# A change to a kernel

A Trainium2 kernel in raw Bass. Each change is traced through the code before it is run; then its result is given, and at the end why.

## The kernel

This version passes the check below.

~~~python
from contextlib import ExitStack
import numpy as np
import concourse.bass as bass
from concourse import mybir
F32 = mybir.dt.float32
I32 = mybir.dt.int32
ALU = mybir.AluOpType
ACT = mybir.ActivationFunctionType
P = 128
FIELDS = 26
VECS = FIELDS + 1
SLOT = 32
PER_MM = P // SLOT
QS = P // PER_MM
TILES_PER_CHUNK = 2
FGROUP = 4
GROUPS = [list(range(f, min(f + FGROUP, VECS))) for f in range(0, VECS, FGROUP)]
BANK = 512
PAIRS = FIELDS * VECS // 2
OFFSET = [f * FIELDS - f * (f - 1) // 2 for f in range(FIELDS)]
GRAM_Q = 8
def dlrm_tower(nc, x, ids, tables, w1, b1, w2, b2, w3, y):
    B, D = x.shape
    T = B // P
    CHUNKS = T // TILES_PER_CHUNK
    H1, H2 = w1.shape[1], w2.shape[1]
    M1, M2 = H1 // P, H2 // P
    NCOL = TILES_PER_CHUNK * P
    SQ = TILES_PER_CHUNK * QS
    PAIR_CHUNKS = [(c, min(P, PAIRS - c)) for c in range(0, PAIRS, P)]
    K1 = len(PAIR_CHUNKS) + 1
    x_v = x.rearrange("(p t) d -> p t d", t=T)
    ids_v = ids.rearrange("(p t) f -> p t f", t=T)
    y_v = y.rearrange("(p t) o -> p (t o)", t=T)
    with ExitStack() as ctx:
        def sb(name, shape, dt=F32):
            return ctx.enter_context(nc.sbuf_tensor(name, shape, dt))
        def ps(name, shape):
            return ctx.enter_context(nc.psum_tensor(name, shape, F32))
        def sem(name):
            return ctx.enter_context(nc.semaphore(name))
        idx = [sb(f"idx{s}", [P, FIELDS], I32) for s in range(2)]
        rows = [sb(f"rows{s}", [P, VECS, D]) for s in range(2)]
        vecs = [sb(f"vecs{s}", [P, QS, PER_MM, SLOT]) for s in range(2)]
        gram = sb("gram", [P, FIELDS, TILES_PER_CHUNK, QS])
        inter = sb("inter", [SQ, PER_MM, PAIRS])
        pairsT = sb("pairsT", [P, len(PAIR_CHUNKS), NCOL])
        denseT = sb("denseT", [P, NCOL])
        hid1 = sb("hid1", [P, M1, NCOL])
        hid2 = sb("hid2", [P, M2, NCOL])
        w1_sb = sb("w1_sb", [P, K1, H1])
        w2_sb = sb("w2_sb", [P, M1, H2])
        w3_sb = sb("w3_sb", [P, M2])
        b1_sb = sb("b1_sb", [P, M1])
        b2_sb = sb("b2_sb", [P, M2])
        y_sb = sb("y_sb", [P, T])
        ident = sb("ident", [P, P])
        tr_ps = [ps(f"tr_ps{b}", [P, FGROUP, P]) for b in range(2)]
        gram_ps = [ps(f"gram_ps{b}", [P, 2, BANK]) for b in range(2)]
        tower_ps = [ps(f"tower_ps{b}", [P, BANK]) for b in range(2)]
        weights_loaded = sem("weights_loaded")
        idx_loaded = [sem(f"idx_loaded{s}") for s in range(2)]
        rows_loaded = [[sem(f"rows_loaded{s}_{g}") for g in range(len(GROUPS))] for s in range(2)]
        dense_loaded = [sem(f"dense_loaded{s}") for s in range(2)]
        rows_free = [sem(f"rows_free{s}") for s in range(2)]
        ident_zeroed = sem("ident_zeroed")
        ident_ready = sem("ident_ready")
        pads_ready = sem("pads_ready")
        tr_ready = sem("tr_ready")
        tr_evac = [sem(f"tr_evac{b}") for b in range(2)]
        gram_ready = sem("gram_ready")
        gram_evac = [sem(f"gram_evac{b}") for b in range(2)]
        tower_ready = sem("tower_ready")
        tower_evac = [sem(f"tower_evac{b}") for b in range(2)]
        y_stored = sem("y_stored")
        pool_gate = sem("pool_gate")
        pe_gate = sem("pe_gate")
        NG = len(GROUPS)
        TRS = TILES_PER_CHUNK * NG
        TR_USES = TRS // 2
        GR = QS // GRAM_Q
        GRS = TILES_PER_CHUNK * GR
        ZGROUPS = [list(range(f, min(f + FGROUP, FIELDS))) for f in range(0, FIELDS, FGROUP)]
        N_Z = len(ZGROUPS)
        N_P = len(PAIR_CHUNKS)
        AT_P = N_Z
        AT_1 = AT_P + N_P
        AT_2 = AT_1 + M1
        AT_3 = AT_2 + M2
        USES = AT_3 + TILES_PER_CHUNK
        assert USES % 2 == 0 and TRS % 2 == 0 and GRS % 2 == 0
        block = ctx.enter_context(nc.Block())
        @block.sync
        def _(sp):
            with sp.Fori(0, CHUNKS) as i:
                for s in range(TILES_PER_CHUNK):
                    sp.wait_ge(rows_free[s], i + 1)
                    sp.dma_start(idx[s][:], ids_v[:, bass.ds(i * TILES_PER_CHUNK + s, 1), :]
                                 .rearrange("p a f -> p (a f)")).then_inc(idx_loaded[s], 16)
                    sp.dma_start(rows[s][:, FIELDS, :], x_v[:, bass.ds(i * TILES_PER_CHUNK + s, 1), :]
                                 .rearrange("p a d -> p (a d)")).then_inc(dense_loaded[s], 16)
            for b in range(2):
                sp.wait_ge(tower_evac[b], CHUNKS * USES // 2 + 1)
            sp.dma_start(y_v, y_sb[:]).then_inc(y_stored, 16)
            sp.wait_ge(y_stored, 16)
        @block.gpsimd
        def _(pool):
            pool.memset(ident[:], 0.0).then_inc(ident_zeroed, 1)
            pool.wait_ge(ident_zeroed, 1)
            pool.affine_select(out=ident[:], in_=ident[:], compare_op=ALU.not_equal, fill=1.0, base=0,
                               pattern=[[-1, P]], channel_multiplier=1).then_inc(ident_ready, 1)
            for s in range(2):
                pool.memset(vecs[s][:], 0.0).then_inc(pads_ready, 1)
            with pool.Fori(0, CHUNKS) as i:
                for s in range(TILES_PER_CHUNK):
                    pool.wait_ge(rows_free[s], i + 1)
                    pool.wait_ge(idx_loaded[s], 16 * i + 16)
                    pool.sem_inc(pool_gate)
                    for g, group in enumerate(GROUPS):
                        for f in group:
                            if f < FIELDS:
                                pool.indirect_dma_start(
                                    out=rows[s][:, f, :], out_offset=None, in_=tables[f][:, :],
                                    in_offset=bass.IndirectOffsetOnAxis(ap=idx[s][:, f:f + 1], axis=0),
                                ).then_inc(rows_loaded[s][g], 16)
        @block.tensor
        def _(pe):
            for s in range(2):
                pe.sem_inc(rows_free[s])
            pe.wait_ge(ident_ready, 1)
            pe.wait_ge(weights_loaded, 16 * 7)
            with pe.Fori(0, CHUNKS) as i:
                for s in range(TILES_PER_CHUNK):
                    for g, group in enumerate(GROUPS):
                        n = s * NG + g
                        pe.wait_ge(rows_loaded[s][g], 16 * len([f for f in group if f < FIELDS]) * (i + 1))
                        if group[-1] == FIELDS:
                            pe.wait_ge(dense_loaded[s], 16 * (i + 1))
                        pe.wait_ge(tr_evac[n % 2], TR_USES * i + n // 2 + 1)
                        for k, f in enumerate(group):
                            last = nc.tensor.transpose(tr_ps[n % 2][:, k, :], rows[s][:, f, :], ident[:])
                        last.then_inc(tr_ready, 1)
                    for b in range(2):
                        pe.wait_ge(tr_evac[b], TR_USES * i + ((s + 1) * NG + 1 - b) // 2 + 1)
                    for r in range(GR):
                        n = s * GR + r
                        pe.wait_ge(gram_evac[n % 2], 2 * (GRS // 2 * i + n // 2 + 1))
                        for k in range(GRAM_Q):
                            q = r * GRAM_Q + k
                            o = gram_ps[n % 2][:, k // 4, (k % 4) * PER_MM * FIELDS:(k % 4 + 1) * PER_MM * FIELDS]
                            last = nc.tensor.matmul(o, vecs[s][:, q, :, :].rearrange("p j f -> p (j f)"),
                                                    vecs[s][:, q, :, 0:FIELDS], start=True, stop=True)
                            if q == 0:
                                last.then_inc(rows_free[s], 1)
                        last.then_inc(gram_ready, 1)
                for b in range(2):
                    pe.wait_ge(gram_evac[b], 2 * (GRS // 2 * (i + 1) + 1))
                def bank(n):
                    pe.wait_ge(tower_evac[n % 2], USES // 2 * i + n // 2 + 1)
                    return tower_ps[n % 2]
                def before(n):
                    for b in range(2):
                        pe.wait_ge(tower_evac[b], USES // 2 * i + (n + 1 - b) // 2 + 1)
                for n, group in enumerate(ZGROUPS):
                    o = bank(n)
                    pe.sem_inc(pe_gate)
                    for k, f in enumerate(group):
                        last = nc.tensor.transpose(o[0:SQ, k * P:(k + 1) * P],
                                                   gram[:, f, :, :].rearrange("p s q -> p (s q)"), ident[:])
                    last.then_inc(tower_ready, 1)
                before(AT_P)
                for c, (at, size) in enumerate(PAIR_CHUNKS):
                    o = bank(AT_P + c)
                    pe.sem_inc(pe_gate)
                    for j in range(PER_MM):
                        last = nc.tensor.transpose(o[0:size, j * SQ:(j + 1) * SQ], inter[:, j, at:at + size],
                                                   ident[0:SQ, 0:SQ])
                    last.then_inc(tower_ready, 1)
                before(AT_1)
                for m in range(M1):
                    o = bank(AT_1 + m)
                    for c, (at, size) in enumerate(PAIR_CHUNKS):
                        nc.tensor.matmul(o[:, 0:NCOL], w1_sb[0:size, c, m * P:(m + 1) * P], pairsT[0:size, c, :],
                                         start=c == 0, stop=False)
                    nc.tensor.matmul(o[:, 0:NCOL], w1_sb[:, K1 - 1, m * P:(m + 1) * P],
                                     denseT[:],
                                     start=False, stop=True).then_inc(tower_ready, 1)
                before(AT_2)
                for m in range(M2):
                    o = bank(AT_2 + m)
                    for c in range(M1):
                        last = nc.tensor.matmul(o[:, 0:NCOL], w2_sb[:, c, m * P:(m + 1) * P], hid1[:, c, :],
                                                start=c == 0, stop=c == M1 - 1)
                    last.then_inc(tower_ready, 1)
                before(AT_3)
                for s in range(TILES_PER_CHUNK):
                    o = bank(AT_3 + s)
                    for c in range(M2):
                        last = nc.tensor.matmul(o[:, 0:1], hid2[:, c, s * P:(s + 1) * P], w3_sb[:, c:c + 1],
                                                start=c == 0, stop=c == M2 - 1)
                    last.then_inc(tower_ready, 1)
        def evacuate(eng, copy, relu, mine, i):
            def tr(n):
                s, g = divmod(n, NG)
                group = GROUPS[g]
                eng.wait_ge(tr_ready, TRS * i + n + 1)
                out = vecs[s][:, :, :, group[0]:group[0] + len(group)].rearrange("p q j f -> p f j q")
                src = tr_ps[n % 2][:, 0:len(group), :].rearrange("p f (j q) -> p f j q", j=PER_MM)
                if group[-1] == FIELDS:
                    copy(denseT[:, s * P:(s + 1) * P], tr_ps[n % 2][:, len(group) - 1, :])
                copy(out, src).then_inc(tr_evac[n % 2], 1)
            for s in range(TILES_PER_CHUNK):
                for g in range(NG):
                    if (s * NG + g) % 2 == mine:
                        tr(s * NG + g)
                for r in range(GR):
                    n = s * GR + r
                    eng.wait_ge(gram_ready, GRS * i + n + 1)
                    for j in (2 * mine, 2 * mine + 1):
                        quad = slice(j * SLOT, (j + 1) * SLOT)
                        src = gram_ps[n % 2][quad, :, 0:4 * PER_MM * FIELDS].rearrange(
                            "p b (k j f) -> p b k j f", k=4, j=PER_MM)[:, :, :, j, :]
                        out = gram[quad, :, s, r * GRAM_Q:(r + 1) * GRAM_Q].rearrange(
                            "p f (b k) -> p b k f", b=2)
                        last = copy(out, src)
                    last.then_inc(gram_evac[n % 2], 1)
            for n in range(USES):
                if n % 2 != mine:
                    continue
                eng.wait_ge(tower_ready, USES * i + n + 1)
                o = tower_ps[n % 2]
                if n < AT_P:
                    for k, f in enumerate(ZGROUPS[n]):
                        src = o[0:SQ, k * P:(k + 1) * P].rearrange("p (j f) -> p j f", j=PER_MM)
                        last = copy(inter[:, :, OFFSET[f]:OFFSET[f] + FIELDS - f], src[:, :, f + 1:VECS])
                elif n < AT_1:
                    size = PAIR_CHUNKS[n - AT_P][1]
                    out = pairsT[0:size, n - AT_P, :].rearrange("p (s j q) -> p j s q", s=TILES_PER_CHUNK, j=PER_MM)
                    last = copy(out, o[0:size, 0:NCOL].rearrange("p (j s q) -> p j s q", j=PER_MM, s=TILES_PER_CHUNK))
                elif n < AT_2:
                    m = n - AT_1
                    last = relu(hid1[:, m, :], o[:, 0:NCOL], b1_sb[:, m:m + 1])
                elif n < AT_3:
                    m = n - AT_2
                    last = relu(hid2[:, m, :], o[:, 0:NCOL], b2_sb[:, m:m + 1])
                else:
                    last = copy(y_sb[:, bass.ds(i * TILES_PER_CHUNK + n - AT_3, 1)], o[:, 0:1])
                last.then_inc(tower_evac[n % 2], 1)
        @block.vector
        def _(dve):
            dve.wait_ge(weights_loaded, 16 * 7)
            dve.wait_ge(pads_ready, 2)
            def copy(o, a):
                return nc.vector.tensor_copy(o, a)
            def relu(o, a, bias):
                return nc.vector.tensor_scalar(o, a, bias, 0.0, ALU.add, ALU.max)
            for evac in (tr_evac[0], gram_evac[0], gram_evac[1], tower_evac[0]):
                dve.sem_inc(evac)
            with dve.Fori(0, CHUNKS) as i:
                evacuate(dve, copy, relu, 0, i)
        @block.scalar
        def _(act):
            full = PAIRS // P
            act.dma_start(w1_sb[:, 0:full, :], w1[0:full * P, :].rearrange("(c p) n -> p c n", p=P)).then_inc(weights_loaded, 16)
            act.dma_start(w1_sb[0:PAIRS - full * P, full, :], w1[full * P:PAIRS, :]).then_inc(weights_loaded, 16)
            act.dma_start(w1_sb[:, K1 - 1, :], w1[PAIRS:PAIRS + D, :]).then_inc(weights_loaded, 16)
            act.dma_start(w2_sb[:], w2.rearrange("(c p) n -> p c n", p=P)).then_inc(weights_loaded, 16)
            with nc.allow_non_contiguous_dma(reason="biases and W_top3 one value per partition"):
                act.dma_start(w3_sb[:], w3.rearrange("(c p) o -> p (c o)", p=P)).then_inc(weights_loaded, 16)
                act.dma_start(b1_sb[:], b1.rearrange("(c p) -> p c", p=P)).then_inc(weights_loaded, 16)
                act.dma_start(b2_sb[:], b2.rearrange("(c p) -> p c", p=P)).then_inc(weights_loaded, 16)
            act.wait_ge(weights_loaded, 16 * 7)
            act.wait_ge(pads_ready, 2)
            def copy(o, a):
                return nc.scalar.activation(o, a, ACT.Copy)
            def relu(o, a, bias):
                return nc.scalar.activation(o, a, ACT.Relu, bias=bias)
            for evac in (tr_evac[1], gram_evac[0], gram_evac[1], tower_evac[1]):
                act.sem_inc(evac)
            with act.Fori(0, CHUNKS) as i:
                evacuate(act, copy, relu, 1, i)
def kernel(**inputs):
    import numpy as _np
    import concourse.bacc as _bacc
    from concourse import mybir as _mybir
    from concourse.bass_utils import run_bass_kernel_spmd as _run
    nc = _bacc.Bacc("TRN2", target_bir_lowering=False, num_devices=1)
    arrays, aps = {}, {}
    for name, a in inputs.items():
        a = _np.ascontiguousarray(a)
        arrays[f"in_{name}"] = a
        aps[name] = nc.dram_tensor(f"in_{name}", a.shape, _mybir.dt.from_np(a.dtype), kind="ExternalInput").ap()
    y = nc.dram_tensor("out_y", (inputs["ids"].shape[0], 1), _mybir.dt.float32, kind="ExternalOutput").ap()
    dlrm_tower(nc, aps["r_dense_x"], aps["ids"], [aps[f"tbl_{f}"] for f in range(FIELDS)],
               aps["W_top1"], aps["b_top1"], aps["W_top2"], aps["b_top2"], aps["W_top3"], y)
    return _run(nc, [arrays], core_ids=[0]).results[0]["out_y"]
~~~

## The check

Each version is built for the chip and then run in the instruction-level simulator with its race detector on. The run must end, and the outputs must be finite and agree with the reference within bounds. A version can fail by a data race, a semaphore race, a deadlock, NaN or inf, wrong values, a read of memory that it has not written, or a refusal by the build. The simulator fills memory that was never written with NaN and refuses most reads of bytes that still belong to an earlier tile.

## Change 1, to the kernel above

~~~diff
--- before.py
+++ after.py
@@ -3,6 +3,7 @@
 import concourse.bass as bass
 from concourse import mybir
 F32 = mybir.dt.float32
+F32R = mybir.dt.float32r
 I32 = mybir.dt.int32
 ALU = mybir.AluOpType
 ACT = mybir.ActivationFunctionType
@@ -14,12 +15,15 @@
 QS = P // PER_MM
 TILES_PER_CHUNK = 2
 FGROUP = 4
-GROUPS = [list(range(f, min(f + FGROUP, VECS))) for f in range(0, VECS, FGROUP)]
+LOOKED_UP = [2, 3, 7, 9, 10, 18]
+GROUPS = [[0, 4, 8, 12], [1, 6, 11, 16], [5, 13, 21], [14, 20, 26], [15, 17, 19], [22, 23, 24, 25]]
+GATHERED = [f for group in GROUPS for f in group if f < FIELDS]
+assert sorted(GATHERED + LOOKED_UP) == list(range(FIELDS))
 BANK = 512
 PAIRS = FIELDS * VECS // 2
 OFFSET = [f * FIELDS - f * (f - 1) // 2 for f in range(FIELDS)]
 GRAM_Q = 8
-def dlrm_tower(nc, x, ids, tables, w1, b1, w2, b2, w3, y):
+def dlrm_tower(nc, x, ids, lookup_ids, tables, w1, b1, w2, b2, w3, y):
     B, D = x.shape
     T = B // P
     CHUNKS = T // TILES_PER_CHUNK
@@ -29,6 +33,13 @@
     SQ = TILES_PER_CHUNK * QS
     PAIR_CHUNKS = [(c, min(P, PAIRS - c)) for c in range(0, PAIRS, P)]
     K1 = len(PAIR_CHUNKS) + 1
+    ROWS = tables[LOOKED_UP[0]].shape[0]
+    KT = -(-ROWS // P)
+    KP = ROWS // KT
+    assert all(tables[f].shape[0] == ROWS == KT * KP for f in LOOKED_UP)
+    NL = len(LOOKED_UP)
+    ONEHOTS = NL // 2
+    assert NL == 2 * ONEHOTS
     x_v = x.rearrange("(p t) d -> p t d", t=T)
     ids_v = ids.rearrange("(p t) f -> p t f", t=T)
     y_v = y.rearrange("(p t) o -> p (t o)", t=T)
@@ -40,8 +51,16 @@
         def sem(name):
             return ctx.enter_context(nc.semaphore(name))
         idx = [sb(f"idx{s}", [P, FIELDS], I32) for s in range(2)]
-        rows = [sb(f"rows{s}", [P, VECS, D]) for s in range(2)]
-        vecs = [sb(f"vecs{s}", [P, QS, PER_MM, SLOT]) for s in range(2)]
+        rows = [sb(f"rows{s}", [P, len(GATHERED) + 1, D]) for s in range(2)]
+        place = {f: n for n, f in enumerate(GATHERED + [FIELDS])}
+        vecs = sb("vecs", [P, TILES_PER_CHUNK, QS, PER_MM, SLOT])
+        table = [sb(f"table{b}", [KP, KT, D]) for b in range(2)]
+        table_hi = sb("table_hi", [KP, NL, KT, D], F32R)
+        table_lo = sb("table_lo", [KP, NL, KT, D], F32R)
+        row_no_i = sb("row_no_i", [KP, KT], I32)
+        row_no = sb("row_no", [KP, KT])
+        ids_bc = [sb(f"ids_bc{h}", [KP, ONEHOTS, NCOL], I32) for h in range(2)]
+        onehot = sb("onehot", [KP, ONEHOTS, KT, NCOL], F32R)
         gram = sb("gram", [P, FIELDS, TILES_PER_CHUNK, QS])
         inter = sb("inter", [SQ, PER_MM, PAIRS])
         pairsT = sb("pairsT", [P, len(PAIR_CHUNKS), NCOL])
@@ -59,6 +78,15 @@
         gram_ps = [ps(f"gram_ps{b}", [P, 2, BANK]) for b in range(2)]
         tower_ps = [ps(f"tower_ps{b}", [P, BANK]) for b in range(2)]
         weights_loaded = sem("weights_loaded")
+        table_loaded = [sem(f"table_loaded{b}") for b in range(2)]
+        table_hi_done = sem("table_hi_done")
+        table_split = sem("table_split")
+        row_no_done = sem("row_no_done")
+        row_no_ready = sem("row_no_ready")
+        ids_bc_loaded = [sem(f"ids_bc_loaded{h}") for h in range(2)]
+        ids_bc_read = [sem(f"ids_bc_read{h}") for h in range(2)]
+        onehot_ready = [sem(f"onehot_ready{n}") for n in range(ONEHOTS)]
+        onehot_used = [sem(f"onehot_used{n}") for n in range(ONEHOTS)]
         idx_loaded = [sem(f"idx_loaded{s}") for s in range(2)]
         rows_loaded = [[sem(f"rows_loaded{s}_{g}") for g in range(len(GROUPS))] for s in range(2)]
         dense_loaded = [sem(f"dense_loaded{s}") for s in range(2)]
@@ -76,7 +104,7 @@
         pool_gate = sem("pool_gate")
         pe_gate = sem("pe_gate")
         NG = len(GROUPS)
-        TRS = TILES_PER_CHUNK * NG
+        TRS = NL + TILES_PER_CHUNK * NG
         TR_USES = TRS // 2
         GR = QS // GRAM_Q
         GRS = TILES_PER_CHUNK * GR
@@ -89,16 +117,36 @@
         AT_3 = AT_2 + M2
         USES = AT_3 + TILES_PER_CHUNK
         assert USES % 2 == 0 and TRS % 2 == 0 and GRS % 2 == 0
+        def lookup_out(n):
+            return tr_ps[n % 2][:, 0:TILES_PER_CHUNK, :]
         block = ctx.enter_context(nc.Block())
         @block.sync
         def _(sp):
-            with sp.Fori(0, CHUNKS) as i:
+            def load_ids_bc(h, chunk):
+                sp.dma_start(ids_bc[h][:], lookup_ids[h * ONEHOTS:(h + 1) * ONEHOTS, bass.ds(chunk * NCOL, NCOL)]
+                             .unsqueeze(0).to_broadcast([KP, ONEHOTS, NCOL])).then_inc(ids_bc_loaded[h], 16)
+            def load_tiles(i):
                 for s in range(TILES_PER_CHUNK):
                     sp.wait_ge(rows_free[s], i + 1)
-                    sp.dma_start(idx[s][:], ids_v[:, bass.ds(i * TILES_PER_CHUNK + s, 1), :]
-                                 .rearrange("p a f -> p (a f)")).then_inc(idx_loaded[s], 16)
-                    sp.dma_start(rows[s][:, FIELDS, :], x_v[:, bass.ds(i * TILES_PER_CHUNK + s, 1), :]
-                                 .rearrange("p a d -> p (a d)")).then_inc(dense_loaded[s], 16)
+                    t = bass.ds(i * TILES_PER_CHUNK + s, 1)
+                    sp.dma_start(idx[s][:], ids_v[:, t, :].rearrange("p a f -> p (a f)")).then_inc(idx_loaded[s], 16)
+                    sp.dma_start(rows[s][:, place[FIELDS], :],
+                                 x_v[:, t, :].rearrange("p a d -> p (a d)")).then_inc(dense_loaded[s], 16)
+            load_tiles(0)
+            for h in range(2):
+                load_ids_bc(h, 0)
+            for n, f in enumerate(LOOKED_UP):
+                if n >= 2:
+                    sp.wait_ge(table_split, n - 1)
+                sp.dma_start(table[n % 2][:], tables[f].rearrange("(p k) d -> p k d", k=KT)).then_inc(
+                    table_loaded[n % 2], 16)
+            with sp.Fori(1, CHUNKS) as i:
+                for h in range(2):
+                    sp.wait_ge(ids_bc_read[h], i)
+                    load_ids_bc(h, i)
+                load_tiles(i)
+            sp.wait_ge(ids_bc_read[0], CHUNKS)
+            load_ids_bc(0, 0)
             for b in range(2):
                 sp.wait_ge(tower_evac[b], CHUNKS * USES // 2 + 1)
             sp.dma_start(y_v, y_sb[:]).then_inc(y_stored, 16)
@@ -109,8 +157,9 @@
             pool.wait_ge(ident_zeroed, 1)
             pool.affine_select(out=ident[:], in_=ident[:], compare_op=ALU.not_equal, fill=1.0, base=0,
                                pattern=[[-1, P]], channel_multiplier=1).then_inc(ident_ready, 1)
+            pool.iota(row_no_i[:], pattern=[[1, KT]], base=0, channel_multiplier=KT).then_inc(row_no_done, 1)
             for s in range(2):
-                pool.memset(vecs[s][:], 0.0).then_inc(pads_ready, 1)
+                pool.memset(vecs[:, s, :, :, VECS:SLOT], 0.0).then_inc(pads_ready, 1)
             with pool.Fori(0, CHUNKS) as i:
                 for s in range(TILES_PER_CHUNK):
                     pool.wait_ge(rows_free[s], i + 1)
@@ -120,7 +169,7 @@
                         for f in group:
                             if f < FIELDS:
                                 pool.indirect_dma_start(
-                                    out=rows[s][:, f, :], out_offset=None, in_=tables[f][:, :],
+                                    out=rows[s][:, place[f], :], out_offset=None, in_=tables[f][:, :],
                                     in_offset=bass.IndirectOffsetOnAxis(ap=idx[s][:, f:f + 1], axis=0),
                                 ).then_inc(rows_loaded[s][g], 16)
         @block.tensor
@@ -130,26 +179,37 @@
             pe.wait_ge(ident_ready, 1)
             pe.wait_ge(weights_loaded, 16 * 7)
             with pe.Fori(0, CHUNKS) as i:
+                for n in range(NL):
+                    o = n % ONEHOTS
+                    pe.wait_ge(tr_evac[n % 2], TR_USES * i + n // 2 + 1)
+                    pe.wait_ge(onehot_ready[o], 2 * i + n // ONEHOTS + 1)
+                    for part in (table_hi, table_lo):
+                        for k in range(KT):
+                            last = nc.tensor.matmul(lookup_out(n), part[:, n, k, :], onehot[:, o, k, :],
+                                                    start=part is table_hi and k == 0,
+                                                    stop=part is table_lo and k == KT - 1)
+                            if part is table_lo and k == KT - 1:
+                                last.then_inc(tr_ready, 1)
                 for s in range(TILES_PER_CHUNK):
                     for g, group in enumerate(GROUPS):
-                        n = s * NG + g
+                        n = NL + s * NG + g
                         pe.wait_ge(rows_loaded[s][g], 16 * len([f for f in group if f < FIELDS]) * (i + 1))
-                        if group[-1] == FIELDS:
+                        if FIELDS in group:
                             pe.wait_ge(dense_loaded[s], 16 * (i + 1))
                         pe.wait_ge(tr_evac[n % 2], TR_USES * i + n // 2 + 1)
                         for k, f in enumerate(group):
-                            last = nc.tensor.transpose(tr_ps[n % 2][:, k, :], rows[s][:, f, :], ident[:])
+                            last = nc.tensor.transpose(tr_ps[n % 2][:, k, :], rows[s][:, place[f], :], ident[:])
                         last.then_inc(tr_ready, 1)
                     for b in range(2):
-                        pe.wait_ge(tr_evac[b], TR_USES * i + ((s + 1) * NG + 1 - b) // 2 + 1)
+                        pe.wait_ge(tr_evac[b], TR_USES * i + (NL + (s + 1) * NG + 1 - b) // 2 + 1)
                     for r in range(GR):
                         n = s * GR + r
                         pe.wait_ge(gram_evac[n % 2], 2 * (GRS // 2 * i + n // 2 + 1))
                         for k in range(GRAM_Q):
                             q = r * GRAM_Q + k
                             o = gram_ps[n % 2][:, k // 4, (k % 4) * PER_MM * FIELDS:(k % 4 + 1) * PER_MM * FIELDS]
-                            last = nc.tensor.matmul(o, vecs[s][:, q, :, :].rearrange("p j f -> p (j f)"),
-                                                    vecs[s][:, q, :, 0:FIELDS], start=True, stop=True)
+                            last = nc.tensor.matmul(o, vecs[:, s, q, :, :].rearrange("p j f -> p (j f)"),
+                                                    vecs[:, s, q, :, 0:FIELDS], start=True, stop=True)
                             if q == 0:
                                 last.then_inc(rows_free[s], 1)
                         last.then_inc(gram_ready, 1)
@@ -199,20 +259,30 @@
                         last = nc.tensor.matmul(o[:, 0:1], hid2[:, c, s * P:(s + 1) * P], w3_sb[:, c:c + 1],
                                                 start=c == 0, stop=c == M2 - 1)
                     last.then_inc(tower_ready, 1)
-        def evacuate(eng, copy, relu, mine, i):
+        def evacuate(eng, copy, relu, mine, i, make_onehots=lambda i, step: None):
+            def lookup(n):
+                eng.wait_ge(tr_ready, TRS * i + n + 1)
+                out = vecs[:, :, :, :, LOOKED_UP[n]].rearrange("p s q j -> p s j q")
+                src = lookup_out(n).rearrange("p s (j q) -> p s j q", j=PER_MM)
+                copy(out, src).then_inc(tr_evac[n % 2], 1)
             def tr(n):
-                s, g = divmod(n, NG)
+                s, g = divmod(n - NL, NG)
                 group = GROUPS[g]
+                step = group[1] - group[0]
                 eng.wait_ge(tr_ready, TRS * i + n + 1)
-                out = vecs[s][:, :, :, group[0]:group[0] + len(group)].rearrange("p q j f -> p f j q")
+                out = vecs[:, s, :, :, group[0]:group[-1] + 1:step].rearrange("p q j f -> p f j q")
                 src = tr_ps[n % 2][:, 0:len(group), :].rearrange("p f (j q) -> p f j q", j=PER_MM)
                 if group[-1] == FIELDS:
                     copy(denseT[:, s * P:(s + 1) * P], tr_ps[n % 2][:, len(group) - 1, :])
                 copy(out, src).then_inc(tr_evac[n % 2], 1)
+            for n in range(NL):
+                if n % 2 == mine:
+                    lookup(n)
+                make_onehots(i, n)
             for s in range(TILES_PER_CHUNK):
                 for g in range(NG):
-                    if (s * NG + g) % 2 == mine:
-                        tr(s * NG + g)
+                    if (NL + s * NG + g) % 2 == mine:
+                        tr(NL + s * NG + g)
                 for r in range(GR):
                     n = s * GR + r
                     eng.wait_ge(gram_ready, GRS * i + n + 1)
@@ -224,6 +294,7 @@
                             "p f (b k) -> p b k f", b=2)
                         last = copy(out, src)
                     last.then_inc(gram_evac[n % 2], 1)
+                    make_onehots(i, NL + n)
             for n in range(USES):
                 if n % 2 != mine:
                     continue
@@ -254,10 +325,40 @@
                 return nc.vector.tensor_copy(o, a)
             def relu(o, a, bias):
                 return nc.vector.tensor_scalar(o, a, bias, 0.0, ALU.add, ALU.max)
+            dve.wait_ge(row_no_done, 1)
+            nc.vector.tensor_copy(row_no[:], row_no_i[:]).then_inc(row_no_ready, 1)
+            for n in range(NL):
+                dve.wait_ge(table_loaded[n % 2], 16 * (n // 2 + 1))
+                nc.vector.tensor_copy(table_hi[:, n], table[n % 2][:]).then_inc(table_hi_done, 1)
+                dve.wait_ge(table_hi_done, n + 1)
+                nc.vector.tensor_tensor(table_lo[:, n], table[n % 2][:], table_hi[:, n].bitcast(F32),
+                                        ALU.subtract).then_inc(table_split, 1)
+            dve.wait_ge(row_no_ready, 1)
+            def onehots(o, h, last):
+                for k in range(KT):
+                    made = nc.vector.tensor_scalar(onehot[:, o, k, :], ids_bc[h][:, o, :], row_no[:, k:k + 1], None,
+                                                   ALU.is_equal)
+                made.then_inc(onehot_ready[o], 1)
+                return made
+            def make_onehots(i, step):
+                o = step - ONEHOTS if step < NL else step - NL
+                h = 1 if step < NL else 0
+                if not 0 <= o < ONEHOTS:
+                    return
+                if o == 0:
+                    dve.wait_ge(ids_bc_loaded[h], 16 * (i + 2 - h))
+                dve.wait_ge(onehot_used[o], 2 * i + 2 - h)
+                onehots(o, h, o == ONEHOTS - 1)
+                if o == ONEHOTS - 1:
+                    dve.sem_inc(ids_bc_read[h])
+            dve.wait_ge(ids_bc_loaded[0], 16)
+            for o in range(ONEHOTS):
+                onehots(o, 0, o == ONEHOTS - 1)
+            dve.sem_inc(ids_bc_read[0])
             for evac in (tr_evac[0], gram_evac[0], gram_evac[1], tower_evac[0]):
                 dve.sem_inc(evac)
             with dve.Fori(0, CHUNKS) as i:
-                evacuate(dve, copy, relu, 0, i)
+                evacuate(dve, copy, relu, 0, i, make_onehots)
         @block.scalar
         def _(act):
             full = PAIRS // P
@@ -290,7 +391,10 @@
         a = _np.ascontiguousarray(a)
         arrays[f"in_{name}"] = a
         aps[name] = nc.dram_tensor(f"in_{name}", a.shape, _mybir.dt.from_np(a.dtype), kind="ExternalInput").ap()
+    order = _np.ascontiguousarray(inputs["ids"]).reshape(P, -1, FIELDS)[:, :, LOOKED_UP].transpose(2, 1, 0)
+    arrays["in_lookup_ids"] = _np.ascontiguousarray(order).reshape(len(LOOKED_UP), -1)
+    lookup_ids = nc.dram_tensor("in_lookup_ids", arrays["in_lookup_ids"].shape, _mybir.dt.int32, kind="ExternalInput").ap()
     y = nc.dram_tensor("out_y", (inputs["ids"].shape[0], 1), _mybir.dt.float32, kind="ExternalOutput").ap()
-    dlrm_tower(nc, aps["r_dense_x"], aps["ids"], [aps[f"tbl_{f}"] for f in range(FIELDS)],
+    dlrm_tower(nc, aps["r_dense_x"], aps["ids"], lookup_ids, [aps[f"tbl_{f}"] for f in range(FIELDS)],
                aps["W_top1"], aps["b_top1"], aps["W_top2"], aps["b_top2"], aps["W_top3"], y)
     return _run(nc, [arrays], core_ids=[0]).results[0]["out_y"]
~~~

### Trace

1. The diff, hunk by hunk.
 - F32R constant; `LOOKED_UP` (6 fields), new `GROUPS` (6 groups), `GATHERED`; new argument `lookup_ids`.
 - `ROWS`, `KT`, `KP`, `NL = 6`, `ONEHOTS = 3`.
 - SBUF: `rows` shrinks to 21 places, `vecs` is merged over both tiles; `table`, `table_hi`, `table_lo`, `row_no_i`, `row_no`, `ids_bc`, `onehot` are new.
 - Semaphores: `table_loaded`, `table_hi_done`, `table_split`, `row_no_done`, `row_no_ready`, `ids_bc_loaded`, `ids_bc_read`, `onehot_ready`, `onehot_used`.
 - `TRS = NL + 2*NG = 18`, `TR_USES = 9`; `lookup_out(n)` uses `tr_ps[n % 2]`.
 - SP: first chunk peeled, id broadcasts, table loads, loop from 1, one extra load at the end.
 - Pool: iota; pad memset only over columns 27 to 31; gathers to `place[f]`.
 - PE: six lookup accumulations before the transposes; shifted indices.
 - Evacuation: `lookup`, strided `tr`, calls to `make_onehots`.
 - DVE: table split, one-hot construction, hook passed to `evacuate`. The host builds `in_lookup_ids`.

2. Do the groups cover every field, and are the strides right? The gathered list has 4+4+3+2+3+4 = 20 fields below 26, and field 26 takes place 20. The slices are 0:13:4, 1:17:5, 5:22:8, 14:27:6, 15:20:2 and 22:26:1, giving 4, 4, 3, 3, 3, 4 columns. These match `group`. The last group member 26 is at k=2, and `tr_ps[n % 2][:, len(group) - 1, :]` reads k=2 for `denseT`. The columns agree.

3. Are all `vecs` bytes written before the gram matmuls read them? Columns 27..31 come from the Pool memset, behind `pads_ready` 2 on both evacuators. The six looked-up columns come from `lookup(n)` for both tiles, and the other 21 from `tr`. PE waits for `TR_USES * i + (NL + (s + 1) * NG + 1 - b) // 2 + 1`: at i=0, s=0 that is 13//2+1 = 7 for b=0 and 12//2+1 = 7 for b=1. The starting increment is 1 and uses 0..11 give 6 per parity, so the total is 7. All writes are covered.

4. Do new operands suit their engines? `tr_ps` is 4*128*4 = 2048 bytes, one bank, and a lookup output is 2*128 fp32 columns, within 512. The accumulation starts on `table_hi`, k=0 and stops on `table_lo`, k=KT-1. Only TensorE writes it, and `tr_ready` rides on the last matmul. DVE writes `table_hi` as F32R in SBUF; `onehot` is F32R from int32 ids against an fp32 [KP,1] scalar. `row_no` is read after `dve.wait_ge(row_no_ready, 1)`, and its int source after `row_no_done`. Stationary partitions and moving partitions are both KP. The value of ROWS is not printed, so the SBUF total cannot be formed exactly.

5. The table split on DVE: n=0 waits `table_loaded[0]` 16, n=1 `table_loaded[1]` 16, n=2 `table_loaded[0]` 32. SP reloads buffer 0 for n=2 after `table_split` 1, and n=5 after 4. `table_lo` reads `table_hi` after `table_hi_done` n+1. Progress is possible for all six.

6. DVE prologue: `ids_bc_loaded[0]` 16 is satisfied by SP's peeled load. Three one-hots are made and each gives `onehot_ready[o]` 1. Then `dve.sem_inc(ids_bc_read[0])` follows with no wait on the last `tensor_scalar`. Can SP's next `load_ids_bc(0, 1)` overwrite ids still being read? The Trainium skill's PSUM page states that an increment on a sequencer-only instruction can fire while an earlier engine instruction is in flight, and that the increment belongs on the producing instruction. Whether `sem_inc` here is such an instruction is not shown. This stays open as a possible race for CHUNKS above 1.

7. PE at i=0. n=0 needs `tr_evac[0] >= 1`, given by DVE's starting increment, and `onehot_ready[0] >= 1`, given. n=1 and n=2 likewise with `onehot_ready[1]` and `[2]`; n=2 needs `tr_evac[0] >= 2`, which DVE's `lookup(0)` gives. n=3 needs `tr_evac[1] >= 2`, given by ScalarE's `lookup(1)`, and `onehot_ready[0] >= 2*0 + 1 + 1 = 2`. That second increment must come from `make_onehots(0, 3)`.

8. DVE at i=0. `lookup(0)` runs at step 0; `lookup(2)` at step 2. Steps 0, 1, 2 give o = -3, -2, -1 and return. Step 3: o = 0, h = 1; `ids_bc_loaded[1]` needs 16*(0+2-1) = 16, satisfied by the peeled load. Then `dve.wait_ge(onehot_used[o], 2 * i + 2 - h)` requires `onehot_used[0] >= 1`.

9. Who increments `onehot_used[0]`? The creation line is `onehot_used = [sem(f"onehot_used{n}") for n in range(ONEHOTS)]`, and the wait is the other occurrence. PE's lookup block ends with `last.then_inc(tr_ready, 1)` and touches nothing else. PE's later increments are `tr_ready`, `rows_free`, `gram_ready`, `tower_ready`, `pe_gate`. SP, Pool and ScalarE never name it; ScalarE's `make_onehots` is the default lambda. The count remains 0 and the wait for 1 is never met.

10. Consequences: DVE stops at step 3 of the first chunk. PE stops at n=3, waiting for `onehot_ready[0]` 2. ScalarE does `lookup(1)` and waits for `tr_ready` 4 while PE has given 3. SP eventually waits on `ids_bc_read[1]`, which only DVE's step 5 would give, or on `tower_evac`. No engine can release another. CHUNKS has no value that avoids this, since the hook runs at i=0.

11. Remaining counts. `onehot_ready` at PE is 2i+1 then 2i+2, matching two productions per chunk. `ids_bc_read[0]` would reach 1 + CHUNKS, and SP's final wait is CHUNKS. Gram steps NL+0..NL+2 fall within GRS = 2*4 = 8. These would balance if the wait at step 8 could pass.

12. Ranking. The missing increment of `onehot_used` stops every schedule in chunk 0. The bare `sem_inc` on `ids_bc_read` is a possible data race that could be noticed earlier, but rests on behaviour not shown. The forecast is a hang with DVE stuck on `onehot_used[0] >= 1`.

Verdict before the run: it deadlocks (chance of passing: 2 in 100).

### Result

The version failed with a data race.

~~~text
RaceCondition: Single-core race (core 0)
WRITE(ids_bc0) without proper synchronization with prior op READ(ids_bc0) which is DVE instruction #21, but this WRITE is only synchronized with DVE instructions through #12. The current op is SDMA packets on HWDGE queue of SP (qSPDynamicHW) engines 0,1,2,3,4 (#12 on engine 0).
Prior Instruction I-742 : DVE TensorScalarPtr out=[dt.float32r@onehot_set+1792:[[6144, 125], [1, 256]]] in=[dt.int32@ids_bc0_set:[[768, 125], [1, 256]], dt.float32@row_no_set+7:[[8, 125], [1, 1]]] op0=AluOpType.is_equal reverse0=False op1=AluOpType.bypass reverse1=False apply_transpose=False is_tensor_scalar_addr=False is_scalar_tensor_tensor=False is_tensor_tensor_scan=False negate_second_output=False  update:S[onehot_ready0]++1
Current Instruction I-80 :  SP DMACopy out=[dt.int32@ids_bc0_set:[[768, 125], [256, 3], [1, 256]], R64[SP_bcreg0_lo:SP_bcreg0_hi]] in=[dt.int32@in_lookup_ids_set:R[SP_tmp_78][[0, 125], [2048, 3], [1, 256]], R64[SP_bcreg0_lo:SP_bcreg0_hi]] queue=qSPDynamicHW mode=Copy oob_is_err=True cce_op=AluOpType.bypass single_packet=False ant_dge_precooked=True  update:S[ids_bc_loaded0]+=16
~~~

## Trying a fix

Step 6 names this fault. DVE #21 reads `ids_bc0`; the bare `dve.sem_inc(ids_bc_read[0])` orders SP's reload (I-80) only after DVE through #12. A self-wait on `onehot_ready` must precede both such increments. Step 9's absent `onehot_used` producer needs mending too.

~~~diff
--- before.py
+++ after.py
@@ -87,5 +87,4 @@
         ids_bc_read = [sem(f"ids_bc_read{h}") for h in range(2)]
         onehot_ready = [sem(f"onehot_ready{n}") for n in range(ONEHOTS)]
-        onehot_used = [sem(f"onehot_used{n}") for n in range(ONEHOTS)]
         idx_loaded = [sem(f"idx_loaded{s}") for s in range(2)]
         rows_loaded = [[sem(f"rows_loaded{s}_{g}") for g in range(len(GROUPS))] for s in range(2)]
@@ -277,7 +276,7 @@
                 copy(out, src).then_inc(tr_evac[n % 2], 1)
             for n in range(NL):
+                make_onehots(i, n)
                 if n % 2 == mine:
                     lookup(n)
-                make_onehots(i, n)
             for s in range(TILES_PER_CHUNK):
                 for g in range(NG):
@@ -348,11 +347,13 @@
                 if o == 0:
                     dve.wait_ge(ids_bc_loaded[h], 16 * (i + 2 - h))
-                dve.wait_ge(onehot_used[o], 2 * i + 2 - h)
+                dve.wait_ge(tr_ready, TRS * i + (1 - h) * ONEHOTS + o + 1)
                 onehots(o, h, o == ONEHOTS - 1)
                 if o == ONEHOTS - 1:
+                    dve.wait_ge(onehot_ready[o], 2 * i + 3 - h)
                     dve.sem_inc(ids_bc_read[h])
             dve.wait_ge(ids_bc_loaded[0], 16)
             for o in range(ONEHOTS):
                 onehots(o, 0, o == ONEHOTS - 1)
+            dve.wait_ge(onehot_ready[ONEHOTS - 1], 1)
             dve.sem_inc(ids_bc_read[0])
             for evac in (tr_evac[0], gram_evac[0], gram_evac[1], tower_evac[0]):
~~~

The self-waits put all id reads before SP's reload. `tr_ready` marks the lookup's last matmul, so it replaces the never-raised `onehot_used`. A hidden cycle goes too: `lookup(4)` awaited PE's n=4, which needs the one-hot made after it at step 4, so `make_onehots` now comes first. Counts are `2 * i + 3 - h` and lookup n = o or o + 3. The risk left is a later fault in code not yet reached. Chance of passing: 84 in 100.

The patched version passed the check.

The pass confirms the five edits together; none was tested alone, and the patched version was not run on a chip. The self-waits cure the race reported at the prologue's increment of `ids_bc_read[0]` and, by the code, the same fault at the increment in `make_onehots`. DVE issues nothing behind the last one-hot of a set until that one-hot has completed, and its `lookup(4)` now follows the one-hot of step 4; its other lookups have no one-hot in their step. The hang and the cycle at step 4 rest on the code, since no run reached them.

## Why change 1 failed

Deciding rule, from the Trainium skill's PSUM and VectorE pages: a semaphore operation runs on the sequencer, which waits only for dispatch, so a bare increment with no wait or drain before it signals no completion. Before the change SP reloaded `idx` and `rows` on `rows_free`, which in the loop is attached to a PE matmul; `ids_bc` and its bare increments are new.

A chip is exposed too: the DMA may land while queued reads remain. Corruption on a chip was not run.

Behind the race, by the code, lay two stops. A count that nothing raises meets no wait for 1 or more: `onehot_used`. And an engine must not wait for a result that needs its own later instruction: with `lookup(n)` ahead of `make_onehots(i, n)`, DVE at step 4 waits for `tr_ready` 18i + 5. PE gives that only after `onehot_ready[1]` reaches 2i + 2, which the same step raises afterwards.

The trace in hindsight. Step 6 found the exact pair, then left it open with "Whether `sem_inc` here is such an instruction is not shown". The VectorE page lists a semaphore op among the things the sequencer handles alone, so the step could have closed as a fault.

Step 12 then ranked it as merely "possible". The race detector needs a missing order, not bad timing. Step 10 itself has SP reaching `ids_bc_read[1]`, which means it has already issued the racing `load_ids_bc(0, 1)`. From DVE that load needs only increments of the prologue, whereas DVE stops at step 3 of chunk 0.

The hang of steps 8 to 10 stands in the printed code, but the run stopped before showing it. Step 11 missed the second stop: "These would balance if the wait at step 8 could pass" holds for the totals, but the order within DVE was not checked. With that wait met, `lookup(4)` would still have stopped DVE one step later. The patched version has neither stop.

To carry over. When a change frees a buffer for a DMA or another engine, check that the increment is attached to the last reading engine instruction, to a later engine instruction of the same engine or to a drain behind it, or follows a wait for that instruction or a drain behind it, and is not a bare `sem_inc` with no such wait or drain before it. With two faults found, a race and a hang, check whether the hang keeps either racing access from being reached, and treat a missing order as certain for a race detector once both accesses are reached. Balanced counts do not exclude a deadlock: check also the order of waits and increments within each engine.
